# A change to a kernel

A Trainium2 kernel in raw Bass. Each change is traced through the code before it is run; then its result is given, and at the end why.

## The kernel

This version passes the check below. Parts that the changes do not touch are left out, as marked.

~~~python
from contextlib import ExitStack
import concourse.bass as bass
from concourse import mybir
ALU = mybir.AluOpType
ACT = mybir.ActivationFunctionType
AX_X = mybir.AxisListType.X
F32 = mybir.dt.float32
F32R = mybir.dt.float32r
I32 = mybir.dt.int32
U32 = mybir.dt.uint32
P = 128
EPS = 1e-5
def xattn_moe_kernel(nc, x, ctx_in, gamma, router_w, w_gate, w_up, w_down, sw_gate, sw_up, sw_down, shared_gate_w, out):
    B, D, L = x.shape
    NH = 8
    DH = D // NH
    T = B * D
    H = L
    E, _, I = w_gate.shape
# ... lines 20 to 23 left out
    QC = L // P
# ... lines 25 to 41 left out
    inv_d = nc.dram_tensor("inverse_sums", (2, 2, L), F32, kind="Internal").ap()
    meta_d = nc.dram_tensor("slot_rows", (SLOTS * P, 2), I32, kind="Internal").ap()
    ctx = ExitStack()
    with ctx:
        def sem(name):
            return ctx.enter_context(nc.semaphore(name))
        def sems(name, n):
            return [sem(f"{name}{j}") for j in range(n)]
        base = (nc.sbuf_base + 31) // 32 * 32
        cursor = [base]
        def place(name, shape, dt=F32):
            n = 4
            for d in shape[1:]:
                n *= d
            t = nc.alloc_sbuf_tensor_at(name, list(shape), dt, offset=cursor[0])
            cursor[0] += (n + 31) // 32 * 32
            assert cursor[0] <= nc.sbuf_usable_end, (name, cursor[0])
            return t
        ident = place("ident", [P, P])
# ... lines 61 to 63 left out
        gam = place("gam", [P, 1])
# ... lines 65 to 71 left out
        stats = place("stats", [P, 2, 6])
        aggr = place("aggr", [P, 2, 2, 2])
        vare = place("vare", [P, 2, 2, 1])
        rstd = place("rstd", [P, 2, 2, 1])
        nmr = place("nmr", [P, 2, 2, 1])
        negmax = place("negmax", [P, QC, 2])
        rsum = place("rsum", [P, QC, 2])
        rinv = place("rinv", [P, QC, 2])
        WCH = 3 * 512
        EW = 2 * HC * I + IC * H
        big = cursor[0]
        cn = [place(f"cn{j}", [P, L]) for j in range(2)]
        kh = [place(f"kh{j}", [P, L], F32R) for j in range(2)]
        kl = [place(f"kl{j}", [P, L], F32R) for j in range(2)]
        qh = [place(f"qh{j}", [P, L], F32R) for j in range(2)]
        ql = [place(f"ql{j}", [P, L], F32R) for j in range(2)]
        xn = place("xn", [P, L])
        rg = place("rg", [NR, H])
        NX = 8
        xb = [place(f"xb{j}", [P, L]) for j in range(NX)]
        vs = [place(f"vs{j}", [P, LC, 4, DH], F32R) for j in range(2)]
        pb = [[place(f"pb{j}{s}", [P, QC, L]) for s in range(2)] for j in range(2)]
        pth = [place(f"pth{j}", [P, L], F32R) for j in range(4)]
# ... lines 95 to 101 stand in the diff
        zrow = place("zrow", [P, H])
        stage1_end = cursor[0]
        cursor[0] = big
        wsp = {c: place(f"wsp{c}", [P, 2, WCH], F32R) for c in (*range(1, SC), 0)}
        cursor[0] = big
        wex = place("wex", [P, E, EW])
        big_end = cursor[0]
        assert stage1_end <= big_end - 4 * (E * EW - 2 * WCH * (SC - 1))
        stg0 = cursor[0]
        stg = [place(f"stg{j}", [P, 3, 512]) for j in range(2)]
        stg_end = cursor[0]
        x_hl = place("x_hl", [P, 2, 2, TB, HC, P], F32R)
        sg = [place(f"sg{j}", [P, 512]) for j in range(2)]
        hh = [place(f"hh{j}", [P, 512], F32R) for j in range(2)]
        hl = [place(f"hl{j}", [P, 512], F32R) for j in range(2)]
        xr = [place(f"xr{j}", [P, H]) for j in (0, 1)]
        tables0 = cursor[0]
        cursor[0] = stg0
        xr += [place(f"xr{j}", [P, H]) for j in (2, 3)]
        W3 = HC * I
        D3 = IC * H
        xg = [place(f"xg{j}", [P, H]) for j in range(2)]
        xT3 = [place(f"xT3{j}", [P, 2, HC, P], F32R) for j in range(2)]
# ... lines 125 to 153 left out
        ez = place("ez", [P, NT])
        cnt = place("cnt", [P, E])
        cmpc = place("cmpc", [P, E, 15])
        nsl = place("nsl", [P, E])
        sst = place("sst", [P, E])
        posf = place("posf", [P, NT, 2])
        sio = place("sio", [1, 4 * NG + 4])
        sioi = place("sioi", [1, 4 * NG + 4], I32)
        scmp = place("scmp", [1, 4 * NG + 4, E - 1])
        sexp = place("sexp", [1, NG + 1, 4])
        packed = place("packed", [1, NG])
        bSS = [ctx.enter_context(nc.psum_tensor(f"scores{j}", [P, 2, 512], F32)) for j in range(2)]
        bank = [bSS[j // 2][:, j % 2, :] for j in range(4)]
        bank += [ctx.enter_context(nc.psum_tensor(f"bank{j}", [P, 512], F32)) for j in range(4, 8)]
        bO, bT = bank[4], bank[5:8]
        P_BANK = (0, 1, 0, 2, 0, 2, 0, 2)
        bG, bU, bY = bank[0:2], bank[2:4], bank[4:8]
        bX3, bG3, bU3, bH3, bY3 = bank[1], (bank[0], bank[4]), (bank[2], bank[5]), bank[3], bank[6:8]
        g_const, g_zero = sem("g_const"), sem("g_zero")
        ld_small = sem("ld_small")
        ld_x, ld_cn = sems("ld_x", NX), sems("ld_cn", 2)
        e_rg, d_rg = sem("e_rg"), sem("d_rg")
        d_stat, d_aggr, d_vare = sems("d_stat", 2), sems("d_aggr", 2), sems("d_vare", 2)
# ... lines 177 to 183 stand in the diff
        g_x2n, e_x2T, a_x2T, e_lg, a_lg = sem("g_x2n"), sem("e_x2T"), sem("a_x2T"), sem("e_lg"), sem("a_lg")
        st_x2, st_x2n, st_x2T = sems("st_x2", 2), sems("st_x2n", 2), sems("st_x2T", 2)
        st_pad = sem("st_pad")
        ld_stg, ld_x2T, ld_xr, st_out = sems("ld_stg", 2), sems("ld_x2T", 2), sems("ld_xr", TB), sems("st_out", TB)
        g_xh, g_xl, g_w0, g_wl = sem("g_xh"), sem("g_xl"), sem("g_w0"), sem("g_wl")
        a_wh, d_wl, a_xh, d_xl = sem("a_wh"), sem("d_wl"), sem("a_xh"), sem("d_xl")
        e_g, e_u, e_d = sem("e_g"), sem("e_u"), sem("e_d")
        a_sg, d_hm, a_hh, d_hl, d_out = sem("a_sg"), sem("d_hm"), sem("a_hh"), sem("d_hl"), sem("d_out")
        d_r, a_r, e_r = sem("d_r"), sem("a_r"), sem("e_r")
        d_k0, a_q0 = sem("d_k0"), sem("a_q0")
        a_wt, d_wt = sem("a_wt"), sem("d_wt")
        st_meta0, st_meta = sem("st_meta0"), sem("st_meta")
        ld_ex = sems("ld_ex", E)
        ld_meta, ld_xg, st_y = sem("ld_meta"), sems("ld_xg", 2), sems("st_y", 2)
        g_wh = sem("g_wh")
        a_wg, d_wg, a_wu, d_wu, a_wd, d_wd, g_wd = sem("a_wg"), sem("d_wg"), sem("a_wu"), sem("d_wu"), sem("a_wd"), sem("d_wd"), sem("g_wd")
        e_tx, a_xt, d_xt, e_g3, e_u3, a_sl, d_h = sem("e_tx"), sem("a_xt"), sem("d_xt"), sem("e_g3"), sem("e_u3"), sem("a_sl"), sem("d_h")
        e_th, a_ht, d_ht, e_d3, a_y, d_hz = sem("e_th"), sem("a_ht"), sem("d_ht"), sem("e_d3"), sem("a_y"), sem("d_hz")
        N_CONST = 13
        R_LS = 2
        R_M = R_LS + 8 + 2 * NT + 7
        R_EV = R_M + 2
        R_TAB = R_EV + NT + 1 + 3 + E + 8
        R_POS = R_TAB + 3 + 2 * TOPK + 1
        def after(eng, s, value):
            if not isinstance(value, int) or value > 0:
                eng.wait_ge(s, value)
# ... lines 211 to 218 left out
        def there(t):
            return not isinstance(t, int) or 0 <= t < NT
# ... lines 221 to 233 left out
                group(i, 4)
            group(SLOTS // 4 - 1, 4)
            group(SLOTS // 4, SLOTS % 4)
        def last_slots(s, ahead):
            return isinstance(s, int) and s + ahead >= SLOTS
        def experts_from(eng, i):
            at = slot_tab[0:1, i:i + 1] if isinstance(i, int) else slot_tab[0:1, bass.ds(i, 1)]
            word = eng.value_load(at, min_val=0, max_val=E ** 5 - 1)
            return [(word // E ** j) % E for j in range(5)]
        block = ctx.enter_context(nc.Block())
        @block.sync
        def _(sp):
            def load_x(t):
                after(sp, g_x2n, t - NX + 1)
                after(sp, st_x2[t % 2], 16 * ((t - NX) // 2 + 1))
                sp.dma_start(xb[t % NX][:, :], x_t[t, :, :]).then_inc(ld_x[t % NX], 16)
            def load_values(t):
                after(sp, e_vt, t - 1)
                after(sp, kl_done, t - 1)
                sp.dma_start(cn[t % 2][:, :], c_t[t, :, :]).then_inc(ld_cn[t % 2], 16)
            def store_rows(t):
                sp.wait_ge(g_x2, t + 1)
                sp.dma_start(x2_t[t, :, :], xb[t % NX][:, :]).then_inc(st_x2[t % 2], 16)
            def store_normed(t):
# ... lines 258 to 269 stand in the diff
            def store_columns(t):
                sp.wait_ge(a_x2T, t + 1)
                sp.dma_start(xT_d[t, :, :], x2T[t % 2][:, :, :].rearrange("p c t -> p (c t)")).then_inc(st_x2T[t % 2], 16)
            g_c = sw_gate.rearrange("(h p) (c n) -> c p h n", p=P, n=P)
            u_c = sw_up.rearrange("(h p) (c n) -> c p h n", p=P, n=P)
            d_c = sw_down.rearrange("(c p) n -> c p n", p=P)
            def load_chunk(c):
                if c == 2 or c == 3:
                    sp.wait_ge(g_wl, 3 * (c - 1))
                after(sp, d_wl, c - 3)
                for n, src in enumerate((g_c[c, :, :, :], u_c[c, :, :, :])):
                    sp.dma_start(stg[c % 2][:, n, :].rearrange("p (h n) -> p h n", h=HC), src).then_inc(ld_stg[c % 2], 16)
                sp.dma_start(stg[c % 2][:, 2, :], d_c[c, :, :]).then_inc(ld_stg[c % 2], 16)
            def load_block(b, par):
                for q in range(2):
                    sp.wait_ge(st_x2T[q], 16 * (TB * (b + 1) // 2))
                after(sp, e_u, SC * (b - 1))
                sp.dma_start(x_hl[:, par, 1, :, :, :].bitcast(F32).rearrange("p t c n -> p t (c n)"),
                             xT_d.rearrange("(b t) p n -> b p t n", t=TB)[b, :, :, :]).then_inc(ld_x2T[par], 16)
            def small_ones():
                sp.dma_start(gam[:, :], gamma.partition_broadcast(P)).then_inc(ld_small, 16)
                sp.dma_start(rg[0:E, :], router_w).then_inc(ld_small, 16)
                sp.dma_start(rg[E:NR, :], shared_gate_w.rearrange("(a h) -> a h", a=1)).then_inc(ld_small, 16)
            def pads():
                sp.wait_ge(g_zero, 1)
                sp.dma_start(out[T:T + P, :], zrow[:, :]).then_inc(st_pad, 16)
                sp.dma_start(xn_d[T:T + P, :], zrow[:, :]).then_inc(st_pad, 16)
            def empty_slots():
# ... lines 298 to 309 stand in the diff
                    load_x(i + 4)
                if there(i):
                    store_inverses(i)
                if i == NT:
                    load_chunk(3)
                if there(i - 1):
                    store_rows(i - 1)
                if i == 2:
                    pads()
                if i == 3:
                    load_chunk(0)
                if i == 5:
                    load_chunk(1)
                if i == 7:
                    load_block(0, 0)
                if i == 10:
                    load_chunk(2)
                if i == NT - 1:
                    load_block(1, 1)
            load_x(0)
            load_values(0)
            load_x(1)
            load_values(1)
            small_ones()
# ... lines 334 to 389 left out
        def _(g):
            gp = nc.gpsimd
# ... lines 392 to 395 left out
            const(gp.memset(ident[:, :], 0.0))
            const(gp.memset(tri[:, :], 1.0))
            const(gp.memset(ones[:, :], 1.0))
            const(gp.memset(mhalf[:, :], -0.5))
            g.wait_ge(g_const, 4)
            const(gp.affine_select(out=ident[:, :], in_=ident[:, :], compare_op=ALU.not_equal, fill=1.0,
                                   base=0, pattern=[[-1, P]], channel_multiplier=1))
            const(gp.affine_select(out=tri[:, :], in_=tri[:, :], compare_op=ALU.is_gt, fill=0.0,
                                   base=0, pattern=[[1, P]], channel_multiplier=-1))
            const(gp.iota(meta[:, :, 0], pattern=[[0, SLOTS]], base=T, channel_multiplier=1))
            const(gp.memset(meta[:, :, 1], 0))
            for k in range(TOPK):
                const(gp.iota(msrc[:, :, k, 0], pattern=[[P, NT]], base=0, channel_multiplier=1))
            const(gp.iota(io8i[:, :], pattern=[[1, E]], base=0, channel_multiplier=0))
            const(gp.iota(thri[:, :], pattern=[[P, 15]], base=P, channel_multiplier=0))
            const(gp.iota(sioi[:, :], pattern=[[1, 4 * NG + 4]], base=0, channel_multiplier=0))
            assert made[0] == N_CONST
            gp.memset(zrow[:, :], 0.0).then_inc(g_zero, 1)
            def inverse_deviation(kind, t):
                g.wait_ge(d_vare[kind], t + 1)
                gp.tensor_tensor(rstd[:, kind, t % 2, :], vare[:, kind, t % 2, :], mhalf[:, :], ALU.pow).then_inc(g_rstd[kind], 1)
            def shift(kind, t):
                g.wait_ge(g_rstd[kind], t + 1)
                gp.tensor_scalar(nmr[:, kind, t % 2, :], aggr[:, kind, t % 2, 0:1], rstd[:, kind, t % 2, :], -1.0,
                                 ALU.mult, ALU.mult).then_inc(g_nmr[kind], 1)
            def queries(t):
                g.wait_ge(g_nmr[0], t + 1)
                after(g, ql_done, 1 if t == 1 else 0)
                gp.tensor_scalar(xn[:, :], xb[t % NX][:, :], rstd[:, 0, t % 2, :], nmr[:, 0, t % 2, :], ALU.mult, ALU.add).then_inc(g_xn, 1)
            def queries_hi(t):
                g.wait_ge(g_xn, t + 1)
                after(g, e_s, 8 * t - 8)
                gp.tensor_copy(qh[t % 2][:, :], xn[:, :]).then_inc(g_qh, 1)
            def queries_lo(t):
                g.wait_ge(g_qh, t)
                gp.tensor_tensor(ql[t % 2][:, :], xn[:, :], qh[t % 2][:, :].bitcast(F32), ALU.subtract).then_inc(ql_done, 1)
            def keys_hi(t):
                g.wait_ge(ld_cn[t % 2], 16 * (t // 2 + 1))
                after(g, e_s, 8 * t - 8)
                gp.tensor_copy(kh[t % 2][:, :], cn[t % 2][:, :]).then_inc(g_kh, 1)
            def keys_lo(t):
                g.wait_ge(g_kh, t)
                after(g, kl_done, 1 if t == 1 else 0)
                gp.tensor_tensor(kl[t % 2][:, :], cn[t % 2][:, :], kh[t % 2][:, :].bitcast(F32), ALU.subtract).then_inc(kl_done, 1)
            def rows_normed(t):
                g.wait_ge(g_nmr[1], t + 1)
# ... lines 442 to 453 stand in the diff
                gp.tensor_tensor(att[t % 2][:, :], att[t % 2][:, :], rgam[:, :], ALU.mult).then_inc(g_att, 1)
            def residual(t):
                g.wait_ge(g_att, t + 1)
                gp.tensor_tensor(xb[t % NX][:, :], xb[t % NX][:, :], att[t % 2][:, :], ALU.add).then_inc(g_x2, 1)
            g.wait_ge(g_const, N_CONST)
            def first_weights(c, n):
                g.wait_ge(ld_stg[c], 48)
                r = slice(n * 512, (n + 1) * 512)
                gp.tensor_copy(wsp[c][:, 0, r], stg[c][:, n, :]).then_inc(g_w0, 1)
                g.wait_ge(g_w0, 3 * c + n + 1)
                gp.tensor_tensor(wsp[c][:, 1, r], stg[c][:, n, :], wsp[c][:, 0, r].bitcast(F32), ALU.subtract).then_inc(g_wl, 1)
            def first_tokens(tt):
                g.wait_ge(ld_x2T[0], 16)
                gp.tensor_copy(x_hl[:, 0, 0, tt, :, :], x_hl[:, 0, 1, tt, :, :].bitcast(F32)).then_inc(g_xh, 1)
                g.wait_ge(g_xh, tt + 1)
                v = x_hl[:, 0, 1, tt, :, :]
                gp.tensor_tensor(v, v.bitcast(F32), x_hl[:, 0, 0, tt, :, :].bitcast(F32), ALU.subtract).then_inc(g_xl, 1)
            def step(i):
                if there(i + 1):
                    queries(i + 1)
                if there(i + 1) and i + 1 > 0:
                    keys_hi(i + 1)
                    queries_hi(i + 1)
                if there(i - 3):
                    rows_normed(i - 3)
                if i == NT:
                    g.wait_ge(e_s, 8 * NT)
                    g.wait_ge(e_vt, NT)
                    for n in range(3):
                        first_weights(1, n)
                if there(i + 1) and i + 1 > 0:
                    queries_lo(i + 1)
                    keys_lo(i + 1)
                if 6 <= i < 9:
                    first_weights(0, i - 6)
                if 9 <= i < 9 + TB:
                    first_tokens(i - 9)
                if there(i - 2):
# ... lines 492 to 499 stand in the diff
                    scaled(i - 1)
                if there(i - 2):
                    shift(1, i - 2)
                if there(i - 1):
                    residual(i - 1)
            over_tiles(step)
            g.wait_ge(d_r, R_POS)
            g.wait_ge(st_meta0, 16)
            for t in range(NT):
                for k in range(TOPK):
                    g.wait_ge(e_u, SC + 5 + (TOPK * t + k) // 3)
                    g.indirect_dma_start(out=meta_d, out_offset=bass.IndirectOffsetOnAxis(ap=posi[:, t, k:k + 1], axis=0),
                                         in_=msrc[:, t, k, :], in_offset=None).then_inc(st_meta, 16)
            g.wait_ge(st_x2n[0], 16 * NI)
            g.wait_ge(st_x2n[1], 16 * NI)
            g.wait_ge(st_pad, 32)
            g.wait_ge(ld_meta, 16)
            g.wait_ge(d_wl, SC - 2)
            def gather(s):
                if s >= 4:
                    g.wait_ge(ld_xg[s % 2], 16 * (s // 2 - 1))
                after(g, e_tx, s - 1)
                g.indirect_dma_start(out=xg[s % 2][:, :], out_offset=None, in_=xn_d,
# ... lines 523 to 532 left out
            def down_tail(s, e):
# ... lines 534 to 541 left out
                gp.tensor_copy(w[0:IR, 0, c], wex[0:IR, e, 2 * W3 + (IC - 1) * H:EW]).then_inc(g_wh, 1)
                g.wait_ge(g_wh, s + 1 if s < SLOTS - 2 else SLOTS - 1)
                gp.tensor_tensor(w[0:IR, 1, c], wex[0:IR, e, 2 * W3 + (IC - 1) * H:EW], w[0:IR, 0, c].bitcast(F32), ALU.subtract).then_inc(g_wd, 1)
# ... lines 545 to 549 left out
            for i in range(NG):
                experts = experts_from(g, i)
                for j in range(min(4, SLOTS - 4 * i)):
                    s = 4 * i + j
                    if s + 4 < SLOTS:
                        gather(s + 4)
                    if s + 1 < SLOTS and s + 1 != SLOTS - 2:
                        down_tail(s + 1, experts[j])
                    scatter(s)
        @block.scalar
        def _(act):
            sc = nc.scalar
            def values_hi(t):
                act.wait_ge(e_vt, t + 1)
                after(act, e_pv, 8 * t - 8)
                sc.activation(vs[t % 2][:, :, 0:4:3, :], bT[1][:, :].rearrange("p (c s d) -> p c s d", c=LC, s=2),
                              ACT.Copy).then_inc(a_vh, 1)
            def exps(t, c, s):
                act.wait_ge(d_max, 4 * t + c + 1)
                after(act, e_t, 8 * (t - 2) + 4 * s + 4)
                after(act, d_rinv, t)
                sc.activation(pb[t % 2][s][:, c, :], bSS[c % 2][:, s, :], ACT.Exp, bias=negmax[:, c, s:s + 1], scale=1.0,
                              accum_out=rsum[:, c, s:s + 1]).then_inc(a_exp, 1)
            def probs_hi(t, n):
# ... lines 574 to 579 stand in the diff
                lo, hi = slice(DH * (1 - s), DH * (2 - s)), slice(DH * s, DH * (s + 1))
                sc.activation(lob[hi, :], bO[lo, :], ACT.Copy).then_inc(a_lob, 1)
            def rows_T(t):
                act.wait_ge(e_x2T, t + 1)
                after(act, st_x2T[t % 2], 16 * (t // 2))
                after(act, e_lg, t - 1)
                sc.activation(x2T[t % 2][:, :, :], bT[1][:, :].rearrange("p (c t) -> p c t", c=HC), ACT.Copy).then_inc(a_x2T, 1)
            def logits(t):
                act.wait_ge(e_lg, t + 1)
                sc.activation(lg_all[:, t, :], bT[2][:, 0:NR], ACT.Copy).then_inc(a_lg, 1)
            def first_queries_hi():
                act.wait_ge(g_xn, 1)
                sc.activation(qh[0][:, :], xn[:, :], ACT.Copy).then_inc(a_q0, 1)
            def weights_hi(c):
                act.wait_ge(ld_stg[c % 2], 48 * (c // 2 + 1))
                sc.activation(wsp[c][:, 0, :], stg[c % 2][:, :, :].rearrange("p a n -> p (a n)"), ACT.Copy).then_inc(a_wh, 1)
            def tokens_hi(b, par):
                act.wait_ge(ld_x2T[par], 16 * (b // 2 + 1) if isinstance(b, int) else 16)
                after(act, e_u, SC * (b - 1))
                sc.activation(x_hl[:, par, 0, :, :, :], x_hl[:, par, 1, :, :, :].bitcast(F32), ACT.Copy).then_inc(a_xh, 1)
            def step(i):
                if i == -1:
                    first_queries_hi()
                if there(i - 1):
# ... lines 604 to 606 left out
                    exps(i, 1, 1)
                if there(i - 1):
                    probs_hi(i - 1, 4)
                    low_half(i - 1, 0)
                    probs_hi(i - 1, 5)
                if there(i):
                    exps(i, 2, 0)
                if there(i - 1):
                    probs_hi(i - 1, 6)
                if there(i):
                    exps(i, 2, 1)
                if there(i - 1):
                    probs_hi(i - 1, 7)
                if there(i):
                    exps(i, 3, 0)
                if there(i - 3):
                    rows_T(i - 3)
                if there(i):
                    exps(i, 3, 1)
                    probs_hi(i, 0)
                if there(i - 1):
                    low_half(i - 1, 1)
                if there(i):
                    probs_hi(i, 1)
                if there(i + 1):
# ... lines 632 to 637 stand in the diff
                    probs_hi(i, 2)
                if there(i + 1):
                    values_hi(i + 1)
            def silu_hi(b, c):
                n = SC * b + c
                p = c % 2
                act.wait_ge(e_g, n + 1)
                prev = n if c == 0 else n - 1
                after(act, d_hl, prev)
                sc.activation(sg[p][:, :], bG[p][:, :], ACT.Silu).then_inc(a_sg, 1)
            def hidden_hi(b, c):
                n = SC * b + c
                p = c % 2
                act.wait_ge(d_hm, n + 1)
                after(act, e_d, n if c == 0 else n - 1)
                sc.activation(hh[p][:, :], sg[p][:, :], ACT.Copy).then_inc(a_hh, 1)
            for i in range(-4, NT + 1):
                step(i)
            act.wait_ge(e_s, 8 * NT)
            weights_hi(2)
            silu_hi(0, 0)
            rows_T(NT - 2)
            hidden_hi(0, 0)
# ... lines 661 to 670 left out
            act.wait_ge(a_lg, NT)
# ... lines 672 to 675 left out
            for c in range(SC):
# ... lines 677 to 684 left out
                if c == 1:
                    act.wait_ge(d_r, R_LS)
                    sc.activation(ls[:, :, :], ls[:, :, :], ACT.Exp).then_inc(a_r, 1)
                    sc.activation(ez[:, :], lg_all[:, :, E], ACT.Exp, scale=-1.0).then_inc(a_r, 1)
            def gate_hi(s, e):
# ... lines 690 to 692 left out
                sc.activation(wg3[:, 0, :], wex[:, e, 0:W3], ACT.Copy).then_inc(a_wg, 1)
            def up_hi(s, e):
                wait_ahead(act, e_u3, s)
                sc.activation(wu3[:, 0, :], wex[:, e, W3:2 * W3], ACT.Copy).then_inc(a_wu, 1)
# ... lines 697 to 706 left out
            def rows_hi(s, j):
                act.wait_ge(e_tx, s + 1)
                wait_ahead(act, e_u3, s - 1)
                sc.activation(xT3[j % 2][:, 0, :, :], bX3[:, :].rearrange("p (c t) -> p c t", c=HC), ACT.Copy).then_inc(a_xt, 1)
            def silu3(s, j):
                wait_ahead(act, e_g3, s + 1)
                wait_ahead(act, e_th, s - 1)
                sc.activation(h3[j % 2][:, 0:I], bG3[j % 2][:, 0:I], ACT.Silu).then_inc(a_sl, 1)
            def hidden_T_hi(s, j):
                wait_ahead(act, e_th, s + 1)
                wait_ahead(act, e_d3, s - 1)
                sc.activation(hT3[j % 2][:, 0, :, :], bH3[:, 0:IC * P].rearrange("p (c t) -> p c t", c=IC), ACT.Copy).then_inc(a_ht, 1)
            def down_tail_hi(e):
                sc.activation(wd3[0:IR, 0, 2 * H:3 * H], wex[0:IR, e, 2 * W3 + 2 * H:EW], ACT.Copy).then_inc(a_wt, 1)
            def last_down_hi(e):
                act.wait_ge(e_g3, SLOTS)
                sc.activation(wg3[:, 0, 0:2 * H], wex[:, e, 2 * W3:2 * W3 + 2 * H], ACT.Copy).then_inc(a_wd, 1)
            def down_hi(s, e):
                wait_ahead(act, e_d3, s)
                sc.activation(wd3[:, 0, 0:2 * H], wex[:, e, 2 * W3:2 * W3 + 2 * H], ACT.Copy).then_inc(a_wd, 1)
            def weigh(s, half, j):
                wait_ahead(act, e_d3, s + 1)
                wait_ahead(act, st_y[j % 2], 16 * half)
                sc.activation(y3[j % 2][:, :], bY3[j % 2][:, :], ACT.Copy,
                              scale=meta[:, s, 1:2].bitcast(F32)).then_inc(a_y, 1)
# ... lines 732 to 768 left out
        def _(dve):
            ve = nc.vector
            def first_norm(t):
                dve.wait_ge(ld_x[t % NX], 16 * (t // NX + 1))
                ve.bn_stats(stats[:, 0, :], xb[t % NX][:, :]).then_inc(d_stat[0], 1)
            def second_norm(t):
                dve.wait_ge(g_x2, t + 1)
                ve.bn_stats(stats[:, 1, :], xb[t % NX][:, :]).then_inc(d_stat[1], 1)
            def aggregate(kind, t):
                dve.wait_ge(d_stat[kind], t + 1)
                after(dve, g_nmr[kind], t - 1)
                ve.bn_aggr(aggr[:, kind, t % 2, :], stats[:, kind, :]).then_inc(d_aggr[kind], 1)
            def variance(kind, t):
                dve.wait_ge(d_aggr[kind], t + 1)
                after(dve, g_rstd[kind], t - 1)
                scale = (float(DH), 1.0)[kind]
                ve.tensor_scalar(vare[:, kind, t % 2, :], aggr[:, kind, t % 2, 1:2], scale, scale * EPS, ALU.mult, ALU.add).then_inc(d_vare[kind], 1)
            def values_lo(t):
                dve.wait_ge(a_vh, t + 1)
                ve.tensor_tensor(vs[t % 2][:, :, 1:3, :], bT[1][:, :].rearrange("p (c s d) -> p c s d", c=LC, s=2),
                                 vs[t % 2][:, :, 0:4:3, :].bitcast(F32), ALU.subtract).then_inc(d_vl, 1)
            def maxima(t, c):
                dve.wait_ge(e_s, 8 * t + 2 * c + 2)
                after(dve, a_exp, 8 * t + 2 * c - 6)
# ... lines 793 to 799 stand in the diff
                ve.tensor_tensor(ptl[n % 4][:, :], bT[P_BANK[n]][:, :], pth[n % 4][:, :].bitcast(F32), ALU.subtract).then_inc(d_ptl, 1)
            def halves(t, s):
                dve.wait_ge(a_lob, 2 * t + s + 1)
                after(dve, g_x2, t - 1)
                r = slice(DH * s, DH * (s + 1))
                ve.tensor_tensor(att[t % 2][r, :], bO[r, :], lob[r, :], ALU.add).then_inc(d_att, 1)
            def router_columns():
                dve.wait_ge(e_rg, 1)
                ve.tensor_copy(rgT[:, :, :], bO[:, 0:HC * NR].rearrange("p (c n) -> p c n", c=HC)).then_inc(d_rg, 1)
            def first_keys():
                dve.wait_ge(ld_cn[0], 16)
                ve.tensor_copy(kh[0][:, :], cn[0][:, :]).then_inc(d_k0, 1)
                dve.wait_ge(d_k0, 1)
                ve.tensor_tensor(kl[0][:, :], cn[0][:, :], kh[0][:, :].bitcast(F32), ALU.subtract).then_inc(kl_done, 1)
            def first_queries_lo():
                dve.wait_ge(a_q0, 1)
                ve.tensor_tensor(ql[0][:, :], xn[:, :], qh[0][:, :].bitcast(F32), ALU.subtract).then_inc(ql_done, 1)
            def weights_lo(c):
                dve.wait_ge(a_wh, c - 1)
                ve.tensor_tensor(wsp[c][:, 1, :], stg[c % 2][:, :, :].rearrange("p a n -> p (a n)"),
                                 wsp[c][:, 0, :].bitcast(F32), ALU.subtract).then_inc(d_wl, 1)
            def tokens_lo(b, par):
                dve.wait_ge(a_xh, b)
                v = x_hl[:, par, 1, :, :, :]
# ... lines 824 to 876 left out
            def hidden(b, c):
# ... lines 878 to 881 left out
                ve.tensor_tensor(sg[p][:, :], bU[p][:, :], sg[p][:, :], ALU.mult).then_inc(d_hm, 1)
                dve.wait_ge(a_hh, n + 1)
                ve.tensor_tensor(hl[p][:, :], sg[p][:, :], hh[p][:, :].bitcast(F32), ALU.subtract).then_inc(d_hl, 1)
            def outputs(b):
                dve.wait_ge(e_d, SC * (b + 1))
                for tt in range(TB):
                    n = TB * b + tt
                    dve.wait_ge(ld_xr[tt], 16 * (b + 1))
                    ve.scalar_tensor_tensor(xr[tt][:, :], bY[tt][:, :], sig[:, n:n + 1], xr[tt][:, :],
                                            ALU.mult, ALU.add).then_inc(d_out, 1)
# ... lines 892 to 900 left out
            def less_maximum():
                dve.wait_ge(a_lg, NT)
# ... lines 903 to 906 left out
            def probabilities():
# ... lines 908 to 913 left out
                step_r(ve.tensor_tensor(ls[:, :, :], ls[:, :, :], bc(rc[:, :].unsqueeze(2), full), ALU.mult))
# ... lines 915 to 922 left out
            def one_hots():
                step_r(ve.tensor_tensor(sm[:, :], tv[:, :, 0], tv[:, :, 1], ALU.add))
                step_r(ve.reciprocal(rc[:, :], sm[:, :]))
                step_r(ve.tensor_tensor(msrc[:, :, :, 1].bitcast(F32), tv[:, :, 0:2], bc(rc[:, :].unsqueeze(2), [P, NT, 2]), ALU.mult))
# ... lines 927 to 941 left out
            def slots():
# ... lines 943 to 951 left out
                step_r(ve.tensor_scalar(packed[:, :], sexp[:, 1:NG + 1, 1], 1.0, None, ALU.mult))
                for at in (sexp[:, 1:NG + 1, 0], sexp[:, 0:NG, 3], sexp[:, 0:NG, 2], sexp[:, 0:NG, 1]):
                    step_r(ve.scalar_tensor_tensor(packed[:, :], packed[:, :], float(E), at, ALU.mult, ALU.add))
                step_r(ve.tensor_copy(slot_tab[:, :], packed[:, :]))
                assert done[0] == R_TAB, done[0]
            def rows():
                step_r(ve.tensor_scalar(sst[:, :], sst[:, :], float(P), None, ALU.mult))
                step_r(ve.tensor_tensor(pre_s[:, :, :], pre_s[:, :, :], carry[:, :, :], ALU.add))
                step_r(ve.tensor_tensor(pre_s[:, :, :], pre_s[:, :, :], bc(sst[:, :].unsqueeze(1), full), ALU.add))
                for k, m in enumerate((m1, m2)):
                    step_r(ve.tensor_tensor(m[:, :, :], m[:, :, :], pre_s[:, :, :], ALU.mult))
# ... lines 963 to 989 left out
            def hidden3(s, j):
                dve.wait_ge(a_sl, s + 1)
                dve.wait_ge(e_u3, s + 1)
                ve.tensor_tensor(h3[j % 2][:, 0:I], bU3[j % 2][:, 0:I], h3[j % 2][:, 0:I], ALU.mult).then_inc(d_h, 1)
# ... lines 994 to 1040 left out
        def _(pe):
            te = nc.tensor
            def freed(*uses):
                for ready, per, t, n in uses:
                    if there(t):
                        pe.wait_ge(ready, per * t + n + 1)
                        return
            def scores(t, par, c):
# ... lines 1049 to 1054 left out
                after(pe, a_exp, 8 * t + 2 * c - 2)
                terms = ((qh, kh), (qh, kl), (ql, kh))
                for n, (a, b) in enumerate(terms):
                    if isinstance(t, int) and t == 0 and c == 0 and n == 2:
                        pe.wait_ge(ql_done, 1)
                    for s in range(2):
                        r = slice(DH * s, DH * (s + 1))
                        ins = te.matmul(bSS[c % 2][:, s, :], a[par][r, c * P:(c + 1) * P], b[par][r, :], start=(n == 0), stop=(n == 2))
                        if n == 2:
                            ins.then_inc(e_s, 1)
            def probs_T(t, par, n):
                s, c = n // LC, n % LC
                if c == 0:
                    pe.wait_ge(a_exp, 8 * t + 7 + s)
                for q in range(QC):
                    ins = te.transpose(bT[P_BANK[n]][:, q * P:(q + 1) * P], pb[par][s][:, q, c * P:(c + 1) * P], ident[:, :])
                ins.then_inc(e_t, 1)
            def times_v(t, par, n):
                s, c = n // LC, n % LC
                if n == 0:
                    if isinstance(t, int) and t == 0:
                        pe.wait_ge(d_rg, 1)
                    pe.wait_ge(d_vl, t + 1)
                if c == 0:
                    after(pe, d_att, 2 * t + s)
                v = vs[par][:, c, 2 * s:2 * s + 2, :].rearrange("p a d -> p (a d)")
                pe.wait_ge(a_pth, 8 * t + n + 1)
# ... lines 1082 to 1087 stand in the diff
                    ins = te.transpose(bT[1][:, c * P:(c + 1) * P], cn[par][:, c * P:(c + 1) * P], ident[:, :])
                ins.then_inc(e_vt, 1)
            def rows_T(t, par):
                pe.wait_ge(g_x2n, t + 1)
                for c in range(HC):
                    ins = te.transpose(bT[1][:, c * P:(c + 1) * P], x2n[par][:, c * P:(c + 1) * P], ident[:, :])
                ins.then_inc(e_x2T, 1)
            def logits(t, par):
                pe.wait_ge(a_x2T, t + 1)
                for c in range(HC):
                    ins = te.matmul(bT[2][:, 0:NR], x2T[par][:, c, :], rgT[:, c, :], start=(c == 0), stop=(c == HC - 1))
                ins.then_inc(e_lg, 1)
            pe.wait_ge(g_const, N_CONST)
            def router_columns():
                pe.wait_ge(ld_small, 48)
                for c in range(HC):
                    ins = te.transpose(bO[:, c * NR:(c + 1) * NR], rg[:, c * P:(c + 1) * P], ident[0:NR, 0:NR])
                ins.then_inc(e_rg, 1)
            def step(i, half, par):
                if there(i - 1):
                    freed((d_ptl, 8, i - 1, 2), (d_ptl, 8, i - 1, 0), (d_ptl, 8, i - 2, 6), (d_ptl, 8, i - 2, 4))
                    probs_T(i - 1, 1 - par, 4)
                    times_v(i - 1, 1 - par, 2)
                    times_v(i - 1, 1 - par, 3)
                    freed((d_ptl, 8, i - 1, 3), (a_lg, 1, i - 4, 0), (d_ptl, 8, i - 2, 7), (d_ptl, 8, i - 2, 5))
                    probs_T(i - 1, 1 - par, 5)
                if there(i):
                    scores(i, par, 3)
                if there(i - 1):
                    freed((d_ptl, 8, i - 1, 4), (d_ptl, 8, i - 1, 2), (d_ptl, 8, i - 1, 0), (d_ptl, 8, i - 2, 6))
                    probs_T(i - 1, 1 - par, 6)
                if there(i - 3):
                    freed((d_vl, 1, i, 0), (d_ptl, 8, i - 1, 1), (a_x2T, 1, i - 4, 0))
                    rows_T(i - 3, 1 - par)
                if there(i - 1):
                    times_v(i - 1, 1 - par, 4)
                    freed((d_ptl, 8, i - 1, 5), (d_ptl, 8, i - 1, 3), (a_lg, 1, i - 4, 0), (d_ptl, 8, i - 2, 7))
                    probs_T(i - 1, 1 - par, 7)
                    times_v(i - 1, 1 - par, 5)
                if there(i + 1):
                    scores(i + 1, 1 - par, 0)
                if there(i - 1):
                    times_v(i - 1, 1 - par, 6)
                if there(i):
                    freed((d_ptl, 8, i - 1, 6), (d_ptl, 8, i - 1, 4), (d_ptl, 8, i - 1, 2), (d_ptl, 8, i - 1, 0))
                    probs_T(i, par, 0)
                if there(i - 1):
                    times_v(i - 1, 1 - par, 7)
# ... lines 1136 to 1144 stand in the diff
                    freed((d_ptl, 8, i, 0), (d_ptl, 8, i - 1, 6), (d_ptl, 8, i - 1, 4), (d_ptl, 8, i - 1, 2))
                    probs_T(i, par, 2)
                if isinstance(i, int) and i == -1:
                    router_columns()
                if there(i + 1):
                    freed((d_ptl, 8, i, 1), (a_x2T, 1, i - 3, 0), (d_vl, 1, i, 0))
# ... lines 1151 to 1156 stand in the diff
                    scores(i + 1, 1 - par, 2)
                if there(i):
                    times_v(i, par, 1)
            def gate_up(b, c, par, parts=(0, 1)):
                n = SC * b + c
                p = c % 2
                prev = n if c == 0 else n - 1
                if c == 0:
                    if b == 0:
                        pe.wait_ge(g_xl, TB)
                    else:
                        pe.wait_ge(d_xl, b)
                if isinstance(b, int) and b == 0:
                    if c < 2:
                        pe.wait_ge(g_wl, 3 * (c + 1))
                    else:
                        pe.wait_ge(d_wl, c - 1)
                w = wsp[c]
                for name in parts:
                    bk, used, s_out = ((bG[p], a_sg, e_g), (bU[p], d_hm, e_u))[name]
                    after(pe, used, prev)
                    for h in range(HC):
                        hi = w[:, 0, name * 512 + h * P:name * 512 + (h + 1) * P]
                        lo = w[:, 1, name * 512 + h * P:name * 512 + (h + 1) * P]
                        xhi, xlo = x_hl[:, par, 0, :, h, :], x_hl[:, par, 1, :, h, :]
                        te.matmul(bk[:, :], hi, xhi, start=(h == 0), stop=False)
                        te.matmul(bk[:, :], hi, xlo, start=False, stop=False)
                        ins = te.matmul(bk[:, :], lo, xhi, start=False, stop=(h == HC - 1))
                    ins.then_inc(s_out, 1)
            def down(b, c):
# ... lines 1187 to 1190 left out
                for tt in range(TB):
# ... lines 1192 to 1194 left out
                    te.matmul(bY[tt][:, :], th, hi, start=(c == 0), stop=False)
                    te.matmul(bY[tt][:, :], th, lo, start=False, stop=False)
                    ins = te.matmul(bY[tt][:, :], tl, hi, start=False, stop=(c == SC - 1))
                ins.then_inc(e_d, 1)
            def rows3(s, half, j):
                pe.wait_ge(ld_xg[j % 2], 16 * (half + 1))
                after(pe, d_xt, s)
                for c in range(HC):
                    ins = te.transpose(bX3[:, c * P:(c + 1) * P], xg[j % 2][:, c * P:(c + 1) * P], ident[:, :])
                ins.then_inc(e_tx, 1)
            def block2(b, par, last):
                for c in range(1, SC):
                    if b > 0 or c > 1:
                        gate_up(b, c, par)
                    if b == 0 and c == 1:
                        pe.wait_ge(a_lg, NT)
                        pe.wait_ge(g_x2, NT)
                    if b == 1 and c == 1:
                        pe.wait_ge(d_r, R_M)
                        pe.wait_ge(d_out, 1)
                        te.matmul(bY[0][:, 0:P], tri[:, :], ls[:, :, :].rearrange("p t e -> p (t e)"), start=True, stop=True)
                        te.matmul(bY[0][:, P:2 * P], ones[:, :], ls[:, :, :].rearrange("p t e -> p (t e)"), start=True, stop=True).then_inc(e_r, 1)
# ... lines 1217 to 1235 left out
            pe.wait_ge(d_ptl, 8 * NT)
# ... lines 1237 to 1240 left out
            pe.wait_ge(a_lg, NT - 1)
# ... lines 1242 to 1244 left out
            def gate_or_up(s, j, m):
# ... lines 1246 to 1250 left out
                for c in range(HC):
                    hi, lo = (w[:, a, c * I:(c + 1) * I] for a in range(2))
                    xhi, xlo = xT3[j % 2][:, 0, c, :], xT3[j % 2][:, 1, c, :]
                    te.matmul(bk[:, 0:I], xhi, hi, start=(c == 0), stop=False)
                    te.matmul(bk[:, 0:I], xhi, lo, start=False, stop=False)
                    ins = te.matmul(bk[:, 0:I], xlo, hi, start=False, stop=(c == HC - 1))
                ins.then_inc(done3, 1)
            def hidden_T(s, j):
# ... lines 1259 to 1262 left out
                for c in range(IC):
                    ins = te.transpose(bH3[:, c * P:(c + 1) * P], h3[j % 2][:, c * P:(c + 1) * P], ident[:, :])
                ins.then_inc(e_th, 1)
            def down3(s, j):
# ... lines 1267 to 1272 left out
                for c in range(IC):
# ... lines 1274 to 1287 left out
                    te.matmul(bY3[j % 2][:, :], thi, hi, start=(c == 0), stop=False)
                    te.matmul(bY3[j % 2][:, :], thi, lo, start=False, stop=False)
                    ins = te.matmul(bY3[j % 2][:, :], tlo, hi, start=False, stop=(c == IC - 1))
# ... lines 1291 to 1325 left out
~~~

## The check

Each version is built for the chip and then run in the instruction-level simulator with its race detector on. The run must end, and the outputs must be finite and agree with the reference within bounds. A version can fail by a data race, a semaphore race, a deadlock, NaN or inf, wrong values, a read of memory that it has not written, or a refusal by the build. The simulator fills memory that was never written with NaN and refuses most reads of bytes that still belong to an earlier tile.

## Change 1, to the kernel above

~~~diff
--- before.py
+++ after.py
@@ -95,7 +95,7 @@
         ptl = [place(f"ptl{j}", [P, L], F32R) for j in range(4)]
         lob = place("lob", [P, L])
         att = [place(f"att{j}", [P, L]) for j in range(2)]
-        rgs = place("rgs", [P, QC, 2])
+        rT8 = place("rT8", [2 * QC, P])
         rgam = place("rgam", [P, L])
         x2n = [place(f"x2n{j}", [P, H]) for j in range(2)]
         x2T = [place(f"x2T{j}", [P, HC, P]) for j in range(2)]
@@ -177,7 +177,7 @@
         g_rstd, g_nmr, g_xn, g_kh, kl_done = sems("g_rstd", 2), sems("g_nmr", 2), sem("g_xn"), sem("g_kh"), sem("kl_done")
         g_qh, ql_done = sem("g_qh"), sem("ql_done")
         e_vt, a_vh, d_vl = sem("e_vt"), sem("a_vh"), sem("d_vl")
-        e_s, d_max, a_exp, d_rinv, g_rgs = sem("e_s"), sem("d_max"), sem("a_exp"), sem("d_rinv"), sem("g_rgs")
+        e_s, d_max, a_exp, d_rinv, e_R, a_Rg = sem("e_s"), sem("d_max"), sem("a_exp"), sem("d_rinv"), sem("e_R"), sem("a_Rg")
         st_inv, ld_inv = sem("st_inv"), sem("ld_inv")
         e_t, a_pth, d_ptl, e_pv = sem("e_t"), sem("a_pth"), sem("d_ptl"), sem("e_pv")
         a_lob, d_att, g_att, g_x2 = sem("a_lob"), sem("d_att"), sem("g_att"), sem("g_x2")
@@ -258,12 +258,11 @@
                 sp.wait_ge(g_x2n, t + 1)
                 sp.dma_start(xn_d[0:T, :].rearrange("(t p) h -> t p h", p=P)[t, :, :], x2n[t % 2][:, :]).then_inc(st_x2n[t % 2], 16)
             def store_inverses(t):
-                sp.wait_ge(g_rgs, t + 1)
+                sp.wait_ge(a_Rg, t + 1)
                 after(sp, g_att, t - 1)
-                for s in range(2):
-                    sp.dma_start(inv_d[t % 2, s, :].rearrange("(c p) -> p c", p=P), rgs[:, :, s], allow_slow_non_contiguous=True).then_inc(st_inv, 16)
+                sp.dma_start(inv_d[t % 2, :, :].rearrange("s (c p) -> c s p", p=P), rT8[:, :]).then_inc(st_inv, 16)
             def load_inverses(t):
-                sp.wait_ge(st_inv, 32 * (t + 1))
+                sp.wait_ge(st_inv, 16 * (t + 1))
                 after(sp, g_att, t)
                 for s in range(2):
                     sp.dma_start(rgam[DH * s:DH * (s + 1), :], inv_d[t % 2, s, :].partition_broadcast(DH)).then_inc(ld_inv, 16)
@@ -298,12 +297,12 @@
                 sp.wait_ge(g_const, N_CONST)
                 sp.dma_start(meta_d.rearrange("(s p) c -> p s c", p=P), meta[:, :, :]).then_inc(st_meta0, 16)
             def step(i):
+                if there(i - 1):
+                    load_inverses(i - 1)
                 if there(i - 3):
                     store_normed(i - 3)
                 if there(i + 2):
                     load_values(i + 2)
-                if there(i - 1):
-                    load_inverses(i - 1)
                 if there(i - 3):
                     store_columns(i - 3)
                 if there(i + 4):
@@ -442,12 +441,6 @@
                 after(g, st_x2n[t % 2], 16 * (t // 2))
                 after(g, e_x2T, t - 1)
                 gp.tensor_scalar(x2n[t % 2][:, :], xb[t % NX][:, :], rstd[:, 1, t % 2, :], nmr[:, 1, t % 2, :], ALU.mult, ALU.add).then_inc(g_x2n, 1)
-            def inverses(t):
-                g.wait_ge(d_rinv, t + 1)
-                after(g, st_inv, 32 * t)
-                if t == 0:
-                    g.wait_ge(ld_small, 48)
-                gp.tensor_scalar(rgs[:, :, :], rinv[:, :, :], gam[:, :], None, ALU.mult).then_inc(g_rgs, 1)
             def scaled(t):
                 g.wait_ge(d_att, 2 * t + 2)
                 g.wait_ge(ld_inv, 32 * (t + 1))
@@ -492,8 +485,6 @@
                     inverse_deviation(1, i - 2)
                 if there(i + 2):
                     inverse_deviation(0, i + 2)
-                if there(i):
-                    inverses(i)
                 if there(i + 2):
                     shift(0, i + 2)
                 if there(i - 1):
@@ -574,6 +565,12 @@
                 act.wait_ge(e_t, 8 * t + n + 1)
                 after(act, e_pv, 8 * t + n - 3)
                 sc.activation(pth[n % 4][:, :], bT[P_BANK[n]][:, :], ACT.Copy).then_inc(a_pth, 1)
+            def inverses(t):
+                act.wait_ge(e_R, t + 1)
+                after(act, st_inv, 16 * t)
+                if t == 0:
+                    act.wait_ge(ld_small, 48)
+                sc.activation(rT8[:, :], bT[2][0:2 * QC, P:2 * P], ACT.Copy, scale=gam[0:2 * QC, :]).then_inc(a_Rg, 1)
             def low_half(t, s):
                 act.wait_ge(e_pv, 8 * t + 4 * s + 4)
                 after(act, d_att, 2 * t - 1 + s)
@@ -632,6 +629,8 @@
                     exps(i + 1, 0, 0)
                 if there(i - 3):
                     logits(i - 3)
+                if there(i):
+                    inverses(i)
                 if there(i + 1):
                     exps(i + 1, 0, 1)
                 if there(i):
@@ -793,7 +792,7 @@
                 ve.tensor_reduce(negmax[:, c, :], bSS[c % 2][:, :, :], AX_X, ALU.max, negate=True).then_inc(d_max, 1)
             def inverse(t):
                 dve.wait_ge(a_exp, 8 * t + 8)
-                after(dve, g_rgs, t)
+                after(dve, e_R, t)
                 ve.reciprocal(rinv[:, :, :], rsum[:, :, :]).then_inc(d_rinv, 1)
             def probs_lo(t, n):
                 dve.wait_ge(a_pth, 8 * t + n + 1)
@@ -1082,6 +1081,9 @@
                 te.matmul(bO[:, :], v, pth[n % 4][:, :], start=(c == 0), stop=False)
                 pe.wait_ge(d_ptl, 8 * t + n + 1)
                 te.matmul(bO[:, :], v, ptl[n % 4][:, :], start=False, stop=(c == LC - 1)).then_inc(e_pv, 1)
+            def inverses(t):
+                pe.wait_ge(d_rinv, t + 1)
+                te.transpose(bT[2][0:2 * QC, P:2 * P], rinv[:, :, :].rearrange("p c s -> p (c s)"), ident[:, :]).then_inc(e_R, 1)
             def values_T(t, half, par):
                 pe.wait_ge(ld_cn[par], 16 * (half + 1))
                 for c in range(LC):
@@ -1136,9 +1138,12 @@
                 if there(i):
                     freed((a_x2T, 1, i - 3, 0), (d_vl, 1, i, 0), (d_ptl, 8, i - 1, 1))
                     probs_T(i, par, 1)
+                if there(i - 3) or there(i):
+                    freed((d_ptl, 8, i - 1, 7), (d_ptl, 8, i - 1, 5), (d_ptl, 8, i - 1, 3), (a_lg, 1, i - 4, 0))
                 if there(i - 3):
-                    freed((d_ptl, 8, i - 1, 7), (d_ptl, 8, i - 1, 5), (d_ptl, 8, i - 1, 3), (a_lg, 1, i - 4, 0))
                     logits(i - 3, 1 - par)
+                if there(i):
+                    inverses(i)
                 if there(i + 1):
                     scores(i + 1, 1 - par, 1)
                 if there(i):
@@ -1151,6 +1156,7 @@
                     values_T(i + 1, half + par, 1 - par)
                 if there(i):
                     freed((a_lg, 1, i - 3, 0), (d_ptl, 8, i - 1, 7), (d_ptl, 8, i - 1, 5), (d_ptl, 8, i - 1, 3))
+                    pe.wait_ge(a_Rg, i + 1)
                     probs_T(i, par, 3)
                     times_v(i, par, 0)
                 if there(i + 1):
~~~

### Trace

1. The hunks, in order.
- SBUF: `rgs` [P, QC, 2] becomes `rT8` [2·QC, P].
- Semaphores: `g_rgs` goes; `e_R` and `a_Rg` come.
- SP `store_inverses`: waits `a_Rg`; one DMA from `rT8` to `inv_d[t % 2]`. `load_inverses` waits `st_inv` 16·(t+1).
- SP `step`: `load_inverses(i - 1)` moves to the front.
- Pool: `inverses` and its call are removed.
- ACT: new `inverses` reads `bT[2][0:2*QC, P:2*P]`, scales by `gam`, writes `rT8`; it is called after `logits(i - 3)`.
- DVE `inverse`: waits `e_R` instead of `g_rgs`.
- PE: new `inverses` transposes `rinv` into `bT[2]`, called after `logits(i - 3)`; the `freed` now also runs when `there(i)`; `a_Rg` i+1 is awaited before `probs_T(i, par, 3)`.

2. Space. `d_max` counts 4 per tile, so QC = 4 and L = H = 512; a [P, L] tile is 2048 bytes. From `big`, in such units: cn/kh/kl/qh/ql 10, xn 1, rg 1, xb 8, vs 4 (LC = 4, DH = 64), pb 16, pth/ptl 8, lob 1, att 2, rgam 1, x2n 2, x2T 2, zrow 1, which is 57 units or 116736 bytes. The assert allows 12288·(SC−1). The old total of 116768 exceeds 110592, so the limit is at least 122880. The new total is 116736 + 512 = 117248, which fits.

3. Operands and values. The transpose takes [128, 8] with `ident[:, :]` and gives [8, 128] in fp32, starting at partition 0. ACT may read PSUM, and its scale `gam[0:8, :]` is an SBUF pointer on the same eight partitions; `ld_small` 48 covers its load at t = 0. Row 2c+s of `rT8` holds `rinv[:, c, s]`, and the destination `"s (c p) -> c s p"` walks c, then s, then p, so the order agrees. The DMA has shape [4, 2, 128] against [8, 128], 1024 elements each; the Trainium skill does not say whether the builder accepts this, and the verdict does not rest on it.

4. First writers. `rT8` is written whole by ACT before `a_Rg` releases the store. The PSUM columns 128:256 of partitions 0 to 7 are written by PE before `e_R` releases ACT. `rinv` is written before `d_rinv` t+1 releases PE, and DVE overwrites it only after `after(dve, e_R, t)`. Nothing unwritten is read.

5. `st_inv`. Can two stores be in flight? Store 1 needs `a_Rg` 2, and ACT `inverses(1)` waits `st_inv` 16 first. Store t needs ACT's wait on 16·t in the same way, up to t = NT−1. One store is in flight at a time, and that wait also protects `rT8` from being overwritten. Slot `inv_d[t % 2]` is reused behind `g_att` t−1, which is `scaled(t-2)`, itself behind `ld_inv` 32·(t−1).

6. Removed Pool waits: `d_rinv`, `st_inv`, `ld_small`. The wait on `d_rinv` i+1 indirectly put `shift(0, i + 2)` after `queries(i)`, which reads the same `nmr` slot. `queries_hi(i)` waits `g_xn` i+1 on Pool in step i−1; for i = 0, `queries(1)` waits `ql_done` 1, which follows `a_q0` and `g_xn` 1. `scaled` and `residual` keep their own waits. Pool no longer reads `gam` here.

7. Cycles. ACT `inverses(i)` needs store i−1. Ahead of it in SP step i−1 stand `load_inverses(i-2)` (store i−2, `g_att` i−2), `store_normed(i-4)`, `load_values(i+1)` (`e_vt` i, `kl_done` i), `store_columns(i-4)` (ACT step i−1) and `load_x`. All come from steps before i. PE's wait on `a_Rg` i+1 needs ACT's `exps(i+1, 0, 0)` and `logits(i-3)`, fed by `scores(i+1, ·, 0)` and PE `logits`, both earlier on PE. PE now blocks on `d_rinv` i+1 ahead of `scores(i+1, ·, 1)` and `probs_T(i, par, 2)`. DVE must run `inverse(i)` before `probs_lo(i, 2)`, since `exps(i+1, 0, 0)` waits `d_rinv` i+1 ahead of `probs_hi(i, 2)`. Its place against `maxima(i+1, 1)` is in the DVE step, which is left out.

8. Bank `bT[2]` (bank 7), earlier users. `P_BANK` sends n = 3, 5, 7 there. At i = 0 no entry of `freed` is there and no printed earlier access exists. At i = 1 PE waits `d_ptl` 8, which is `probs_lo(0, 7)`, itself behind `a_pth` 8; at i = 5 it waits 40. The transpose therefore follows the readers of the probabilities. It also follows the `logits` matmuls: the Trainium skill, "PSUM — Partial Sum Buffer", states that matmuls start and complete in program order, so the finished sum is not disturbed when bits are cleared.

9. Bank 7, later users. `probs_T(i, par, 3)` waits `a_lg` i−2 and `a_Rg` i+1, so both ACT reads end before it writes. That side is closed by the new wait.

10. Bank 7, ACT `logits(i-3)` against PE `inverses(i)`. Take i = 3, the first step with both. PE runs `logits(0)`, raises `e_lg` to 1, and next runs `inverses(3)`, whose only wait is `pe.wait_ge(d_rinv, t + 1)`, value 4. It does not wait on `a_lg`. ACT `logits(0)` waits `act.wait_ge(e_lg, t + 1)` and reads `bT[2][:, 0:NR]` on all 128 partitions. Is that read held until `e_R` 4? The earlier ACT waits include `probs_hi(3, 1)` on `e_t` 26, `low_half(2, 1)` on `e_pv` 24, and `exps(4, 0, 0)` on `d_max` 17 (from `e_s` 34), `e_t` 20 and `d_rinv` 4. Every PE instruction behind these precedes `logits(0)` in PE's step. On ACT `e_R` 4 is awaited only in `inverses(3)`, after the read. Is the transpose held until the read ends? `d_rinv` 4 must precede the read, since `exps(4, 0, 0)` waits for it, so it cannot follow it. The two are unordered, and both are released at about the same moment. The bytes differ (columns 0:NR against 128:256), but partitions 0 to 7 lie in quadrant 0 of the same bank. The same page of the Trainium skill states that a TensorE write and a ScalarE read on one bank and quadrant collide even at disjoint columns. The pair repeats for every i from 3 to NT−1; from i = NT on there is no `inverses`.

11. Weighing. Space, values, `st_inv` and the removed waits close. The shape pairing of step 3 and the DVE order of step 7 depend on things not printed. The missing order in step 10 follows from printed lines and holds on every schedule, first at i = 3. The forecast is a PSUM bank conflict on bank 7, reported as a data race between PE's transpose of `rinv` and ACT's copy of the logits.

Verdict before the run: it fails with a data race (chance of passing: 14 in 100).

### Result

The version failed with a data race.

~~~text
PsumBankConflict: PSUM bank conflict (core 0): Activation READ(bank7) and the earlier PE WRITE(bank7) both use PSUM bank 7, partitions 0-31, and nothing orders them: the earlier instruction is PE instruction #286 and engine Activation is only synchronized with PE instructions through #285.
Prior Instruction I-7204 :  PE Matmult wait:S[d_rinv]>=4 out=[dt.float32@bank7_set+128:[[512, 8], [1, 128]]] in=[dt.float32@ident_49_set:[[128, 128], [1, 128]], dt.float32@rinv_68_set:[[8, 128], [1, 8]]] start_tensor_calc=True stop_tensor_calc=True is_transpose=True tile_size=(128, 32) tile_position=(0, 0)  update:S[e_R]++1
Current Instruction I-2580 : ACT Activation wait:S[e_lg]>=1 out=[dt.float32@lg_all_55_set:[[144, 128], [1, 9]]] in=[dt.float32@bank7_set:[[512, 128], [1, 9]], 0, 1, 0] func=ActivationFunctionType.Copy  update:S[a_lg]++1
~~~

## Trying a fix

Step 10 found this fault. The prior instruction is PE's `inverses(3)`, instruction #286, waiting `d_rinv` >= 4; the current one is ACT's `logits(0)`, waiting `e_lg` >= 1. ACT is synchronized only through #285. Bank 7, partitions 0-31, needs an `a_lg` wait before the transpose.

~~~diff
--- before.py
+++ after.py
@@ -1083,4 +1083,5 @@
                 te.matmul(bO[:, :], v, ptl[n % 4][:, :], start=False, stop=(c == LC - 1)).then_inc(e_pv, 1)
             def inverses(t):
+                after(pe, a_lg, t - 2)
                 pe.wait_ge(d_rinv, t + 1)
                 te.transpose(bT[2][0:2 * QC, P:2 * P], rinv[:, :, :].rearrange("p c s -> p (c s)"), ident[:, :]).then_inc(e_R, 1)
~~~

At i = 3 the transpose now waits `a_lg` 1, the end of ACT `logits(0)`; each later tile waits t-2, and tiles 0 to 2 have no logits to wait for. ACT reaches that read through `exps(i+1, 0, 0)`, whose scores and maxima depend only on earlier work, so no cycle appears in printed lines. The DVE order is left out, but `d_rinv` already blocked PE there. A second hidden fault is the remaining risk. Chance of passing: 88 in 100.

The patched version passed the check.

The run confirms that the `a_lg` wait orders bank 7 in the simulator; the patched version was not run on a chip. The patch cures the fault and keeps the whole change. It gives up the overlap between ACT's logits copy and PE's transpose, with `scores(i + 1, 1 - par, 1)` behind it. The same wait could stand before the call `inverses(i)` in PE's `step`. The forecast's `exps(i+1, 0, 0)` is absent at i = NT−1; in the printed ACT lines the read there follows `probs_hi(i, 1)`, whose `probs_T(i, par, 1)` also stands ahead of the transpose on PE.

## Why change 1 failed

The deciding rule is in the Trainium skill, "PSUM — Partial Sum Buffer": order is owed per bank and quadrant, not per address. Before the change, the next PE write to this bank after the logits was `probs_T(i, par, 3)`, held by `freed((a_lg, 1, i - 3, 0), ...)`. The new transpose came ahead of that wait.

On a chip. By that page an overlap raises `PSUM_COLLISION` and can corrupt the logits read (not run on a chip).

The trace in hindsight. Step 10 decided it and holds: it named the pair, the trip i = 3 and the missing order.

The patched version keeps the [8, 128] to [4, 2, 128] DMA and PE's wait on `d_rinv`. Its pass settles the builder doubt of step 3 and the cycle doubt of step 7 for the build and the simulator.

Step 7 left the place of `inverse(i)` to the left-out DVE step. In step 10, the argument through `exps(4, 0, 0)` does not carry to i = NT−1, where `exps(i + 1, 0, 0)` is absent. "At about the same moment" in step 10 is a guess about timing.

To carry over. When a change adds an access to a PSUM bank, list every access, read or write, that another engine makes to that bank and quadrant, and check that each one is ordered before or after the new access, by a wait or a chain of waits; disjoint columns give no protection.
